# A change to a kernel

A Trainium2 kernel in raw Bass. Each change is traced through the code before it is run; then its result is given, and at the end why.

## The inputs

From the reference program:

~~~python
kernel_name = 'mk_adaln_attn_ffn_d1_seqx_r8_6bf23b'
~~~

The reference program's inputs, by name, type and shape:

~~~text
x: float32 [2, 512, 128]
cond_8: float32 [2, 8]
L0_cond_W_up: float32 [8, 256, 128]
L0_cond_b_up: float32 [8, 256]
L0_cond_W_gate: float32 [8, 256, 128]
L0_cond_b_gate: float32 [8, 256]
L0_cond_W_down: float32 [8, 128, 256]
L0_cond_b_down: float32 [8, 128]
L0_attn_Wq: float32 [128, 128]
L0_attn_bq: float32 [128]
L0_attn_Wk: float32 [128, 128]
L0_attn_bk: float32 [128]
L0_attn_Wv: float32 [128, 128]
L0_attn_bv: float32 [128]
L0_attn_Wo: float32 [128, 128]
L0_attn_bo: float32 [128]
L0_attn_conv_w: float32 [16, 16, 3]
L0_attn_conv_b: float32 [16]
L0_cond2_W_base: float32 [128, 128]
L0_cond2_b_base: float32 [128]
L0_cond2_As: float32 [8, 16, 128]
L0_cond2_Bs: float32 [8, 128, 16]
L0_ffn_wg: float32 [128, 8]
L0_ffn_w1: float32 [8, 128, 512]
L0_ffn_b1: float32 [8, 512]
L0_ffn_w2: float32 [8, 512, 128]
L0_ffn_b2: float32 [8, 128]
~~~

## The kernel

This version passes the check below. Parts that the changes do not touch are left out, as marked.

~~~python
import numpy as np
import concourse.bass as bass
from concourse import mybir
from contextlib import ExitStack
B, S, C = 2, 512, 128
H, DH, TAPS = 16, 8, 3
E, HE, HID = 8, 256, 512
T = B * S
NT = T // 128
QT = S // 128
G = 4
NG = H // G
U = G * QT
RING = 8
AHEAD = 4
TURN = 10
AT_PE = {(0, 10): 0, (0, 12): 3, (0, 14): 2, (1, 1): 6, (1, 3): 1, (1, 6): 7, (NG - 1, 10): 4, (NG - 1, 13): 5}
AT_ACT = {(0, 11): 0, (0, 14): 3, (0, 15): 2, (1, 7): 7, (NG - 1, 11): 4, (NG - 1, 14): 5}
AT_DVE = {(0, 13): 3, (1, 2): 6, (1, 4): 1, (1, 5): 7, (1, 6): 13, (1, 9): 8, (NG - 1, 10): 9, (NG - 1, 12): 10,
          (NG - 1, 14): 5}
CAP = T // E
VW = 32
NJ = HID // 128
BQ, BK, BO, BB, CW = 0, 1, 2, 3, 4
CB = CW + H * TAPS
B1 = CB + H
WG = B1 + E * NJ
LW = WG + E
BV = LW + B
NCOLS = BV + C
WU, EB = 0, HE
WGT = EB + 5
WD = WGT + HE
EW = WD + 2 * C
ID, TRI, IO8, IP, IOTA = 0, 128, 256, 264, 272
NCONST = IOTA + E * CAP
def build(nc, cond, wexp, xT, wqkvo, lora, cols, b2row, w1, w2, consts, out, swap):
    f32, f32r = mybir.dt.float32, mybir.dt.float32r
    u32 = mybir.dt.uint32
    ALU, ACT, AX = mybir.AluOpType, mybir.ActivationFunctionType, mybir.AxisListType
    with ExitStack() as ctx:
        def sb(name, shape, dt=f32):
            return ctx.enter_context(nc.sbuf_tensor(name, shape, dt))
        def sem(name):
            return ctx.enter_context(nc.semaphore(name))
        banks = [ctx.enter_context(nc.psum_tensor(n, [128, 512], f32))
                 for n in ("sc0", "sc1", "sc2", "sc3", "tp0", "tp1", "pvbank", "misc")]
        SC, TP, PV, MISC = banks[0:4], banks[4:6], banks[6], banks[7]
        FRONT = [banks[0:4], banks[4:8]]
# ... lines 50 to 73 left out
        RAW = sb("RAW", [128, S])
# ... lines 75 to 78 left out
        V = sb("V", [128, B, QT, H, DH])
# ... lines 80 to 91 left out
        PT = sb("PT", [128, 16 * S])
        rec = sb("rec", [128, QT, 2, G // 2])
        O = sb("O", [128, QT, C])
        OT = sb("OT", [128, S])
        q32 = [RAW, OT]
        x1T, zT = yT[:, 0, :], yT[:, 1, :]
        X1 = sb("X1", [128, NT, C])
        Zh = sb("Zh", [128, NT, C], f32r)
        Zl = sb("Zl", [128, NT, C], f32r)
        lg = sb("lg", [128, QT, E])
        es = sb("es", [128, QT, E])
# ... lines 103 to 108 left out
        SR = sb("SR", [128, T])
        D = sb("D", [128, NT, T], f32r)
        EOh, EOl = Zh, Zl
        flat = PT[:, :]
        half, cross_words = 8 * S, 4 * QT * 96
        PTA = flat[:, 0:half].rearrange("p (g k c) -> p g k c", g=G, k=QT)
        PTB = flat[:, half:half + 2 * cross_words].rearrange("p (w i k c) -> p w i k c", w=2, k=QT, i=4)
        PTC = flat[:, half + 2 * cross_words:16 * S].rearrange("p (w k c) -> p w k c", w=2, k=QT)
        staging = w2s[:, :, :, :].rearrange("p e j c -> p (e j c)")
        TB = staging[:, 0:2 * cross_words].rearrange("p (w i k c) -> p w i k c", w=2, k=QT, i=4)
        PTX = staging[:, cross_words:cross_words + 2048].rearrange("p (h k c) -> p h k c", h=2, k=QT)
        Ub = [[flat[:, (4 * b + i) * 512:(4 * b + i + 1) * 512] for i in range(2)] for b in range(B)]
        Tb = [[flat[:, (4 * b + 2 + i) * 512:(4 * b + 3 + i) * 512] for i in range(2)] for b in range(B)]
        Sb_ = [[flat[:, 4096 + (4 * b + i) * 512:4096 + (4 * b + i + 1) * 512] for i in range(2)] for b in range(B)]
        Hb = [[flat[:, 4096 + (4 * b + 2 + i) * 512:4096 + (4 * b + 3 + i) * 512] for i in range(2)] for b in range(B)]
        DT = flat[:, 0:1024]
        HT = [flat[:, 1024 + 512 * i:1536 + 512 * i].rearrange("p (j s) -> p j s", j=NJ) for i in range(2)]
        CT = flat[:, 2048:3072]
        OUT = flat[:, 3072:4096].rearrange("p (t m) -> p t m", t=NT)
        COMB = [[t[:, i, :] for t in (Qh, Ql, Kh, Kl) for i in range(2)],
                [D[:, e, 0:S] for e in range(E)]]
        EO = [ta, tc_]
        STAGE_BANK = [[MISC] * 8, [TP[0], SC[2], SC[3], TP[1], MISC, PV, SC[2], TP[0]]]
        names = """spare cond cmax cidx up0 up1 down0 down1 xt0 xt1 wq lora cols b2 w1 w2 cst outd
            hb bsc ones kpad vpad wefmm wefe
            mlp ut sm hm ymm yev qmm kmm vmm qev qhi qlo kev vev
            cw ac d kc hi lo sc mx ex tp tpx eva evx tb tm0 tm1 ts0 ts1 vst pv raw
            otr rcp on o2t ote wo x1 xtr xte zmm zte ztr zhi zlo lgm nl nla nr msk cum rt wfm wft wgm wge wpm wpe
            slt wze dg srm sre disp0 dsp dtea dted onr k0 kl0 eo hmm heva hevd eom eoh eol dt2
            cmb cte ftr fo""".split()
        s = {n: sem("s_" + n) for n in names}
        block = ctx.enter_context(nc.Block())
        def last_pair(b, g, u):
            return b == B - 1 and isinstance(g, int) and g == NG - 1 and u >= U // 2
        def by_blocks(b, g, u):
            return u % 8 in (0, 2, 4) and not last_pair(b, g, u)
        def by_pe(b, g, u):
            at = u % 8
            return 10 * (NG * b + g) + 5 * (u // 8) + (at // 2 if at % 2 == 0 or at < 7 or last_pair(b, g, u) else 4)
        def nth_blocks(b, g, u):
            return 6 * (NG * b + g) + 3 * (u // 8) + u % 8 // 2
        @block.sync
        def _(sp):
            sp.dma_start(condS[:, :], cond).then_inc(s["cond"], 16)
# ... lines 153 to 164 left out
            def cross(pair, w, gi):
                sp.wait_ge(s["tb"], 3 * pair + 3)
                sp.wait_ge(s["pv"], pair)
                sp.dma_start(swap[:, w, :, :], TB[:, w, :, :, :].rearrange("p i k c -> p i (k c)"))\
                    .then_inc(s[f"ts{w}"], 16)
                sp.wait_ge(s[f"ts{w}"], 16 * gi + 16)
                by_source = swap.rearrange("(i p) w j n -> p w j i n", i=4)
                for j in range(4):
                    sp.dma_start(PTB[32 * j:32 * j + 32, w, :, :, :].rearrange("p i k c -> p i (k c)"),
                                 by_source[:, w, j, :, :]).then_inc(s[f"tm{w}"], 16)
# ... lines 175 to 186 left out
        def _(pool):
# ... lines 188 to 194 left out
            def fetch_taps(hd, o, n):
                src = col[:, CW + TAPS * o:CW + TAPS * (o + 1)] if isinstance(o, int) else \
                    col[:, bass.ds(CW + TAPS * o, TAPS)]
                if not isinstance(hd, int) or hd > 1:
                    pool.wait_ge(s["d"], hd - 1)
                pool.tensor_copy(cwS[:, n, :], src).then_inc(s["cw"], 1)
            def low_half(hd, n):
                pool.wait_ge(s["cw"], hd + 2)
                pool.wait_ge(s["hi"], hd + 1)
                pool.tensor_tensor(Kl[:, n, :], kc[:, n, :], Kh[:, n, :].bitcast(f32), ALU.subtract)\
                    .then_inc(s["lo"], 1)
            def outer_taps(hd, b, n):
                pool.tensor_scalar(ta[:, :], Kp[:, b, 0:S], cwS[:, n, 0:1], 1.0, ALU.mult, ALU.mult)\
                    .then_inc(s["ac"], 1)
                pool.tensor_scalar(tc_[:, :], Kp[:, b, 2:S + 2], cwS[:, n, 2:3], 1.0, ALU.mult, ALU.mult)\
                    .then_inc(s["ac"], 1)
                pool.wait_ge(s["ac"], 2 * hd)
                if not isinstance(hd, int) or hd >= 2:
                    pool.wait_ge(s["kc"], hd - 1)
                pool.tensor_tensor(td[:, n, :], ta[:, :], tc_[:, :], ALU.add).then_inc(s["d"], 1)
# ... lines 215 to 226 left out
            def group(b, g):
                for j in range(G):
# ... lines 229 to 231 left out
                    if isinstance(g, int) and hd + 4 >= B * H:
# ... lines 233 to 236 left out
                        continue
                    fetch_taps(hd + 4, o - H if over else o, j % 2)
                    low_half(hd + 2, j % 2)
                    outer_taps(hd + 4, b + 1 if over else b, j % 2)
# ... lines 241 to 245 left out
        def _(act):
# ... lines 247 to 260 left out
            def y(b):
                act.wait_ge(s["ymm"], b + 1)
                act.activation(yT[:, b, :], FRONT[b][0][:, :], ACT.Identity, bias=we[:, b, EB + 4:EB + 5])\
                    .then_inc(s["yev"], 1)
            def keys(b):
                act.wait_ge(s["kmm"], b + 1)
                act.activation(Kp[:, b, 1:S + 1], FRONT[b][1][:, :], ACT.Identity, bias=col[:, BK:BK + 1])\
                    .then_inc(s["kev"], 1)
            def high_queries(b):
                act.wait_ge(s["qev"], b + 1)
                act.activation(Qh[:, b, :], q32[b][:, :], ACT.Copy).then_inc(s["qhi"], 1)
            def high_first(hd):
                act.wait_ge(s["kc"], hd + 1)
                act.activation(Kh[:, hd, :], kc[:, hd, :], ACT.Copy).then_inc(s["hi"], 1)
# ... lines 275 to 281 left out
            def high_half(hd, n):
                act.wait_ge(s["kc"], hd + 1)
                act.wait_ge(s["sc"], QT * (hd - 1))
                act.activation(Kh[:, n, :], kc[:, n, :], ACT.Copy).then_inc(s["hi"], 1)
            def exp(n, k):
                act.wait_ge(s["mx"], n + 2)
                act.activation(Pb[:, k, :], Pb[:, k, :], ACT.Exp, bias=nbias[:, k:k + 1], scale=-1.0)\
                    .then_inc(s["ex"], 1)
            def stage_values(b, g):
                act.wait_ge(s["pv"], 2 * (NG * b + g) + 1)
                src = V[:, b, :, bass.ds(G * g, G), :] if not isinstance(g, int) else \
                    V[:, b, :, G * g:G * g + G, :]
                act.activation(Vst[:, :, :, 0:DH], src, ACT.Copy).then_inc(s["vst"], 1)
            def after(b, k):
                tiles = slice(QT * b, QT * (b + 1))
                bank = STAGE_BANK[b][k]
                by_token = bank[:, :].rearrange("p (t m) -> p t m", t=QT)
                if k == 0:
                    act.wait_ge(s["o2t"], b + 1)
                    act.activation(OT[:, :], bank[:, :], ACT.Copy).then_inc(s["ote"], 1)
                elif k == 2:
                    act.wait_ge(s["zmm"], b + 1)
                    act.activation(zT, bank[:, :], ACT.Identity, bias=bz[:, b:b + 1]).then_inc(s["zte"], 1)
                elif k == 3:
                    act.wait_ge(s["nl"], b + 1)
                    act.activation(es[:, :, :], lg[:, :, :], ACT.Exp).then_inc(s["nla"], 1)
                elif k == 4:
                    act.wait_ge(s["xtr"], b + 1)
                    act.activation(X1[:, tiles, :], by_token, ACT.Copy).then_inc(s["xte"], 1)
                elif k == 5:
                    act.wait_ge(s["ztr"], b + 1)
                    act.activation(Zh[:, tiles, :], by_token, ACT.Copy).then_inc(s["zhi"], 1)
                elif k == 7:
                    act.wait_ge(s["srm"], b + 1)
                    act.activation(SR[:, S * b:S * (b + 1)], bank[:, :], ACT.Copy).then_inc(s["sre"], 1)
            def unit(b, g, u):
                n = U * (NG * b + g) + u
                hd = H * b + G * g + u // QT
                if b == 1 and isinstance(g, int) and (g, u) in AT_ACT:
                    after(0, AT_ACT[g, u])
                if u % 2 == 1 or u % 8 == 6 and not last_pair(b, g, u):
                    nth = by_pe(b, g, u)
                    bank = TP[1 if last_pair(b, g, u) else by_pe(0, 0, u) % 2]
                    half_tile = u % QT // 2
                    dst = PTA[:, u // QT % G, :, half_tile * 128:(half_tile + 1) * 128] if u % 2 else \
                        PTC[:, u // 8, :, :]
                    act.wait_ge(s["tp"], nth + 2)
                    act.activation(dst, bank[:, :].rearrange("p (k q) -> p k q", k=QT), ACT.Copy)\
                        .then_inc(s["eva"], 1)
                if not isinstance(g, int) or n + AHEAD < U * NG * B:
                    exp(n + AHEAD, (u + AHEAD) % RING)
                if u % QT == 3 and (not isinstance(g, int) or hd + 3 < B * H):
                    high_half(hd + 3, (u // QT + 1) % 2)
                if u == 9:
                    stage_values(b, g)
            for k in range(AHEAD):
                exp(k, k)
            high_half(2, 0)
            for u in range(TURN):
                if u == 2:
                    high_queries(1)
                elif u == 9:
                    act.wait_ge(s["vev"], B)
                    act.wait_ge(s["vpad"], 2)
                unit(0, 0, u)
            act.wait_ge(s["ones"], 1)
            act.wait_ge(s["cst"], 16)
            act.activation(ones_r[:, :], ones[:, :], ACT.Copy).then_inc(s["onr"], 1)
            act.activation(tri_r[:, :], cst[:, TRI:TRI + 128], ACT.Copy).then_inc(s["onr"], 1)
            with act.Fori(0, NG - 1) as g:
                for u in range(TURN, U + TURN):
                    unit(0, g + u // U, u % U)
            for u in range(TURN, U):
                unit(0, NG - 1, u)
            for u in range(NG * U):
                unit(1, u // U, u % U)
            for k in (0, 2, 3, 4, 5):
                after(1, k)
            act.wait_ge(s["dsp"], 1)
            act.activation(DT[:, 0:512], SC[0][:, :], ACT.Copy).then_inc(s["dtea"], 1)
            def hidden(e):
                act.wait_ge(s["hmm"], e + 1)
                if e >= 2:
                    act.wait_ge(s["eom"], e - 1)
                for j in range(NJ):
                    act.activation(HT[0][:, j, :], SC[2][:, j * 128:(j + 1) * 128], ACT.Relu,
                                   bias=col[:, B1 + NJ * e + j:B1 + NJ * e + j + 1]).then_inc(s["heva"], 1)
            after(1, 7)
            hidden(0)
            for e in range(E):
                if e % 2 == 1 and e + 1 < E:
                    hidden(e + 1)
                act.wait_ge(s["eo"], e + 1)
                act.activation(EOh[:, e, :], EO[e % 2][:, 0:C], ACT.Copy).then_inc(s["eoh"], 1)
            for i in range(NT // 2):
                act.wait_ge(s["cmb"], 1 + i // 2)
                act.activation(CT[:, i * 256:(i + 1) * 256], (PV, MISC)[i // 2][:, i % 2 * 256:(i % 2 + 1) * 256],
                               ACT.Copy).then_inc(s["cte"], 1)
        @block.vector
        def _(dve):
            dve.memset(nbias[:, 0:1], 0.0)
            dve.memset(nbias[:, 1:2], 0.0).then_inc(s["raw"], 1)
            dve.memset(nbias[:, 2:3], 0.0).then_inc(s["mx"], 1)
            dve.memset(nbias[:, 3:4], 0.0).then_inc(s["on"], 1)
            dve.memset(spare[:, 0:2], 0.0).then_inc(s["spare"], 1)
            dve.wait_ge(s["cond"], 16)
            for b in range(B):
                dve.max(cmax[:, 8 * b:8 * b + 8], condS[:, E * b:E * b + E]).then_inc(s["cmax"], 1)
            for b in range(B):
                dve.wait_ge(s["cmax"], b + 1)
# ... lines 392 to 398 left out
            for b in range(B):
                dve.wait_ge(s[f"up{b}"], 16)
                dve.tensor_scalar(hb[:, b, :], we[:, b, EB:EB + 2], 0.5, None, ALU.mult).then_inc(s["hb"], 1)
                dve.wait_ge(s["wefmm"], B)
                dve.tensor_tensor(weff[:, b, :], MISC[:, b * C:(b + 1) * C], lo_w[:, 2, :], ALU.add)\
                    .then_inc(s["wefe"], 1)
            def middle_tap(hd, b, o, n):
                at = CW + TAPS * o + 1
                w = col[:, at:at + 1] if isinstance(o, int) else col[:, bass.ds(at, 1)]
                dve.wait_ge(s["d"], hd)
                if not isinstance(hd, int) or hd > 2:
                    dve.wait_ge(s["lo"], hd - 2)
                elif hd == 2:
                    dve.wait_ge(s["kl0"], 1)
                dve.scalar_tensor_tensor(kc[:, n, :], Kp[:, b, 1:S + 1], w, td[:, n, :], ALU.mult, ALU.add)\
                    .then_inc(s["kc"], 1)
# ... lines 415 to 424 left out
            def queries(b):
                dve.wait_ge(s["qmm"], b + 1)
                dve.tensor_scalar(q32[b][:, :], FRONT[b][2][:, :], col[:, BQ:BQ + 1], -float(DH) ** -0.5,
                                  ALU.add, ALU.mult).then_inc(s["qev"], 1)
            def low_queries(b):
                dve.wait_ge(s["qhi"], b + 1)
                dve.tensor_tensor(Ql[:, b, :], q32[b][:, :], Qh[:, b, :].bitcast(f32), ALU.subtract)\
                    .then_inc(s["qlo"], 1)
            def values(b):
                dve.wait_ge(s["vmm"], b + 1)
                bv = col[:, BV:BV + C].rearrange("p (a c) -> p a c", a=1).broadcast_to([128, QT, C])
                dve.tensor_tensor(V[:, b, :, :, :].rearrange("p k h d -> p k (h d)"),
                                  FRONT[b][3][:, :].rearrange("p (k c) -> p k c", k=QT), bv, ALU.add)\
                    .then_inc(s["vev"], 1)
            def first_head():
                dve.wait_ge(s["kev"], 1)
                dve.wait_ge(s["kpad"], 2 * B)
                dve.tensor_scalar(kw[:, :], Kp[:, 0, 0:S], col[:, CW:CW + 1], None, ALU.mult).then_inc(s["k0"], 1)
                queries(0)
                dve.wait_ge(s["k0"], 1)
                dve.scalar_tensor_tensor(kv[:, :], Kp[:, 0, 2:S + 2], col[:, CW + 2:CW + 3], kw[:, :],
                                         ALU.mult, ALU.add).then_inc(s["k0"], 1)
                dve.wait_ge(s["k0"], 2)
                dve.scalar_tensor_tensor(kc[:, 0, :], Kp[:, 0, 1:S + 1], col[:, CW + 1:CW + 2], kv[:, :],
                                         ALU.mult, ALU.add).then_inc(s["kc"], 1)
# ... lines 450 to 455 left out
            def maximum(n, k, o):
                cb = col[:, CB + o:CB + o + 1] if isinstance(o, int) else col[:, bass.ds(CB + o, 1)]
                dve.wait_ge(s["sc"], n + 1)
                dve.tensor_scalar(Pb[:, k, :], SC[k % 4][:, :], cb, None, ALU.subtract, ALU.min,
                                  accum_out=nbias[:, k:k + 1]).then_inc(s["mx"], 1)
            def raw_out(b, g):
                dve.wait_ge(s["pv"], 2 * (NG * b + g) + 1)
                dve.wait_ge(s["otr"], NG * b + g)
                dve.tensor_copy(RAW[:, :], PV[:, :]).then_inc(s["raw"], 1)
            def normalise(b, g):
                dve.wait_ge(s["otr"], NG * b + g + 1)
                t = MISC[:, :].rearrange("p (i t j w) -> p t i j w", i=2, t=QT, j=2)
                dve.reciprocal(rec[:, :, :, :], t[:, :, :, :, DH]).then_inc(s["rcp"], 1)
                dve.wait_ge(s["rcp"], NG * b + g)
                if isinstance(g, int):
                    at = (g - 1) % NG * G * DH
                    dst = O[:, :, at:at + G * DH]
                else:
                    dst = O[:, :, bass.ds(G * DH * (g - 1), G * DH)]
                for i in range(2):
# ... lines 476 to 478 left out
            def over_experts(a):
                return a.rearrange("p (t a) -> p t a", a=1).broadcast_to([128, QT, E])
            io8 = cst[:, IO8:IO8 + E].rearrange("p (a e) -> p a e", a=1).broadcast_to([128, QT, E])
            lmax, ssum, gmax, idx, pos, s1 = (r1[:, i, :] for i in range(6))
            def after(b, k):
                tiles = slice(QT * b, QT * (b + 1))
                bank = MISC if k > 7 else STAGE_BANK[b][k]
                n = [9 * b + {6: 4, 13: 7}.get(k, 0)]
                def step(ins):
                    n[0] += 1
                    ins.then_inc(s["nr"], 1)
                    dve.wait_ge(s["nr"], n[0])
                if k == 1:
                    dve.wait_ge(s["wo"], b + 1)
                    dve.scalar_tensor_tensor(x1T, bank[:, :], col[:, BO:BO + 1], xTs[:, S * b:S * (b + 1)],
                                             ALU.add, ALU.add).then_inc(s["x1"], 1)
                elif k == 5:
                    dve.wait_ge(s["zhi"], b + 1)
                    dve.tensor_tensor(Zl[:, tiles, :], bank[:, :].rearrange("p (t m) -> p t m", t=QT),
                                      Zh[:, tiles, :].bitcast(f32), ALU.subtract).then_inc(s["zlo"], 1)
                elif k == 3:
                    L = bank[:, 0:QT * E].rearrange("p (t e) -> p t e", e=E)
                    dve.wait_ge(s["lgm"], b + 1)
                    step(dve.tensor_reduce(lmax, L, AX.X, ALU.max))
                    step(dve.tensor_tensor(eq[:, :, :], L, over_experts(lmax), ALU.is_equal))
                    step(dve.scalar_tensor_tensor(eq[:, :, :], eq[:, :, :], -float(E), io8, ALU.mult, ALU.add))
                    step(dve.tensor_reduce(idx, eq[:, :, :], AX.X, ALU.min))
                    dve.scalar_tensor_tensor(mask[:, tiles, :], io8, -float(E), over_experts(idx),
                                             ALU.add, ALU.is_equal).then_inc(s["msk"], 1)
                    dve.tensor_tensor(lg[:, :, :], L, over_experts(lmax), ALU.subtract).then_inc(s["nl"], 1)
                elif k == 6:
                    dve.wait_ge(s["cum"], b + 1)
                    cum = bank[:, 64:64 + QT * E].rearrange("p (t e) -> p t e", e=E)
                    step(dve.tensor_tensor(eq[:, :, :], cum, mask[:, tiles, :].bitcast(f32), ALU.mult))
                    step(dve.tensor_reduce(pos, eq[:, :, :], AX.X, ALU.add))
                    step(dve.scalar_tensor_tensor(s1, idx, float(CAP), pos, ALU.mult, ALU.add))
                    dve.scalar_tensor_tensor(slot[:, tiles], pos, float(CAP), s1, ALU.is_le, ALU.mult)\
                        .then_inc(s["slt"], 1)
                elif k == 13:
                    dve.wait_ge(s["nla"], b + 1)
                    step(dve.tensor_reduce(ssum, es[:, :, :], AX.X, ALU.add))
                    step(dve.reciprocal(gmax, ssum))
                    dve.scalar_tensor_tensor(gval[:, tiles], pos, float(CAP), gmax, ALU.is_le, ALU.mult)\
                        .then_inc(s["rt"], 1)
                elif k == 7:
                    dve.wait_ge(s["slt"], b + 1)
                    per_token = slot[:, tiles].rearrange("p (q a) -> p q a", a=1).broadcast_to([128, QT, 128])
                    dve.tensor_tensor(diag[:, :, :], ident.rearrange("p (a c) -> p a c", a=1)
                                      .broadcast_to([128, QT, 128]), per_token, ALU.mult).then_inc(s["dg"], 1)
                elif k in (8, 9, 10, 11):
                    t = QT * b + k - 8
                    dve.wait_ge(s["slt"], b + 1)
                    dve.tensor_scalar(D[:, t, :], cst[:, IOTA:IOTA + T], slot[:, t:t + 1], None, ALU.is_equal)\
                        .then_inc(s["disp0"], 1)
            def weights(k):
                at = MISC[:, B * C + B:B * C + B + B * E].rearrange("p (b e) -> p b e", e=E)
                if k == 0:
                    dve.wait_ge(s["wfm"], 1)
                    dve.tensor_copy(weffT[:, :, :], MISC[:, 0:B * C].rearrange("p (b m) -> p b m", b=B))\
                        .then_inc(s["wft"], 1)
                elif k == 1:
                    dve.wait_ge(s["wgm"], 1)
                    dve.tensor_copy(wz[:, :, :], MISC[:, 0:B * C].rearrange("p (b m) -> p b m", b=B))\
                        .then_inc(s["wze"], 1)
                    dve.tensor_scalar(bz[:, :], MISC[:, B * C:B * C + B], col[:, BB:BB + 1], None, ALU.add)\
                        .then_inc(s["wze"], 1)
                    dve.tensor_copy(weffg, at).then_inc(s["wge"], 1)
                    dve.wait_ge(s["wze"], 2)
                    for b in range(B):
                        dve.tensor_scalar(bzg[:, b, :], col[:, WG:WG + E], bz[:, b:b + 1], None, ALU.mult)\
                            .then_inc(s["wge"], 1)
                else:
                    dve.wait_ge(s["wpm"], 1)
                    dve.tensor_copy(wzg, at).then_inc(s["wpe"], 1)
            def unit(b, g, u):
                n = U * (NG * b + g) + u
                m, j = u + AHEAD, u // QT
                if not (isinstance(g, int) and b + g == 0):
                    if u == 8:
                        raw_out(b, g)
                    elif u == 9:
                        normalise(b, g)
                if b == 1 and isinstance(g, int) and (g, u) in AT_DVE:
                    after(0, AT_DVE[g, u])
                if not isinstance(g, int) or n + AHEAD < U * NG * B:
                    over = isinstance(g, int) and G * g + m // QT >= H
                    if not isinstance(g, int) or n >= 4:
                        gone = (b, g, u - 4) if u >= 4 else (b, g - 1, u + U - 4)
                        if by_blocks(*gone):
                            dve.wait_ge(s["tb"], nth_blocks(*gone) + 1)
                        elif last_pair(*gone) and u % 2 == 0:
                            dve.wait_ge(s["tpx"], (u - 4 - U // 2) // 2 + 1)
                        else:
                            dve.wait_ge(s["tp"], by_pe(*gone) + 2)
                    maximum(n + AHEAD, m % RING, G * g + m // QT - (H if over else 0))
                half_tile, w = u % QT // 2, u // (2 * QT)
                if last_pair(b, g, u) and u % 2 == 0:
                    dve.wait_ge(s["tpx"], (u - U // 2) // 2 + 1)
                    if u == U // 2:
                        dve.wait_ge(s["ts1"], 16 * (B * NG - 1))
                    dve.tensor_copy(PTX[:, j % 2, :, half_tile * 128:(half_tile + 1) * 128],
                                    TP[0][:, :].rearrange("p (k q) -> p k q", k=QT))\
                        .then_inc(s["evx"], 1)
                elif by_blocks(b, g, u):
                    if u % (2 * QT) == 0 and (not isinstance(g, int) or b + g > 0):
                        dve.wait_ge(s[f"ts{w}"], 16 * (NG * b + g))
                    dve.wait_ge(s["ex"], n + 2)
                    at = 64 * (j % 2) + 32 * half_tile
                    dve.transpose(TB[:, w, :, :, at:at + 32].rearrange("p i k c -> p k i c"),
                                  Pb[:, u % RING, :].rearrange("p (k i c) -> p k i c", i=4, c=32)).then_inc(s["tb"], 1)
                if u % QT == 2 and (not isinstance(g, int) or H * b + G * g + j + 3 < B * H):
                    over = isinstance(g, int) and G * g + j + 3 >= H
                    middle_tap(H * b + G * g + j + 3, b + 1 if over else b,
                               G * g + j + 3 - (H if over else 0), (j + 1) % 2)
            for k in range(AHEAD):
                maximum(k, k, 0)
# ... lines 595 to 608 left out
                    unit(0, g + u // U, u % U)
            for u in range(TURN, 2 * U):
                unit(0, NG - 2 + u // U, u % U)
            dve.wait_ge(s["cst"], 16)
            for u in range(NG * U):
                unit(1, u // U, u % U)
            def spread(e, b):
                dve.tensor_scalar(COMB[b][e], SR[:, S * b:S * (b + 1)], cst[:, IP + e:IP + e + 1],
                                  None, ALU.is_equal).then_inc(s["dt2"], 1)
            dve.wait_ge(s["pv"], 4 * NG + 1)
            dve.wait_ge(s["otr"], B * NG)
            dve.tensor_copy(RAW[:, 0:384], PV[:, 0:384]).then_inc(s["raw"], 1)
            dve.wait_ge(s["pv"], 4 * NG + 2)
            dve.tensor_copy(RAW[:, 384:512], SC[3][:, 0:128]).then_inc(s["raw"], 1)
            dve.wait_ge(s["sre"], 1)
            spread(0, 0)
            spread(1, 0)
            normalise(1, NG)
            after(0, 11)
            for e in range(2, 6):
                spread(e, 0)
            for k in (3, 1, 5, 6, 8, 9, 10, 11, 7, 13):
                after(1, k)
            spread(6, 0)
            spread(7, 0)
            dve.wait_ge(s["dsp"], 2)
            dve.tensor_copy(DT[:, 512:1024], SC[1][:, :]).then_inc(s["dted"], 1)
            dve.wait_ge(s["b2"], 16)
            for e in range(E):
                if e % 2 == 0:
                    dve.wait_ge(s["hmm"], e + 2)
                    if e >= 2:
                        dve.wait_ge(s["eom"], e)
                    for j in range(NJ):
                        at = B1 + NJ * (e + 1) + j
                        dve.tensor_scalar(HT[1][:, j, :], SC[3][:, j * 128:(j + 1) * 128],
                                          col[:, at:at + 1], 0.0, ALU.add, ALU.max).then_inc(s["hevd"], 1)
                if e == 0:
                    dve.wait_ge(s["sre"], 2)
                spread(e, 1)
                dve.wait_ge(s["eom"], e + 1)
                if e >= 2:
                    dve.wait_ge(s["eoh"], e - 1)
                    dve.wait_ge(s["eol"], e - 1)
                dve.tensor_tensor(EO[e % 2][:, 0:C], TP[e % 2][:, 0:C], b2s[:, e * C:(e + 1) * C], ALU.add)\
                    .then_inc(s["eo"], 1)
                dve.wait_ge(s["eoh"], e + 1)
                dve.tensor_tensor(EOl[:, e, :], EO[e % 2][:, 0:C], EOh[:, e, :].bitcast(f32), ALU.subtract)\
                    .then_inc(s["eol"], 1)
            for t in range(NT):
                dve.wait_ge(s["ftr"], t // 2 + 1)
                dve.scalar_tensor_tensor(OUT[:, t, :], SC[t // 2][:, t % 2 * 128:(t % 2 + 1) * 128],
                                         gval[:, t:t + 1], X1[:, t, :], ALU.mult, ALU.add).then_inc(s["fo"], 1)
        @block.tensor
        def _(pe):
            def keep_busy(bank, n):
                for _ in range(n):
                    pe.matmul(bank[:, 0:128], ones[:, :], ones[:, :], start=True, stop=True)
            pe.wait_ge(s["ones"], 1)
            keep_busy(SC[0], 10)
            pe.wait_ge(s["lora"], 16)
            for b in range(B):
                pe.wait_ge(s["bsc"], b + 1)
                pe.matmul(MISC[:, b * C:(b + 1) * C], lo_w[:, 0, :], bs[:, b, :], start=True, stop=True)\
                    .then_inc(s["wefmm"], 1)
            for b in range(B):
# ... lines 675 to 685 left out
            def gated(b):
                pe.wait_ge(s["ut"], 4 * b + 2)
                for i in range(2):
                    pe.wait_ge(s["hm"], 2 * b + i + 1)
                    mm = pe.matmul(FRONT[b][0][:, :], we[:, b, WD + i * C:WD + (i + 1) * C], Hb[b][i],
                                   start=(i == 0), stop=(i == 1))
                mm.then_inc(s["ymm"], 1)
            def project(b):
                bank = FRONT[b]
                pe.wait_ge(s["yev"], b + 1)
                pe.matmul(bank[1][:, :], wq[:, 1, :], yT[:, b, :], start=True, stop=True).then_inc(s["kmm"], 1)
                pe.matmul(bank[2][:, :], wq[:, 0, :], yT[:, b, :], start=True, stop=True).then_inc(s["qmm"], 1)
                for k in range(QT):
                    mm = pe.matmul(bank[3][:, k * 128:(k + 1) * 128], yT[:, b, k * 128:(k + 1) * 128], wq[:, 2, :],
                                   start=True, stop=True)
                mm.then_inc(s["vmm"], 1)
# ... lines 702 to 705 left out
            def scores(n, hd, b, u):
                k, q = u % 4, u % QT
                qh, ql = Qh[:, b, q * 128:(q + 1) * 128], Ql[:, b, q * 128:(q + 1) * 128]
                h2 = (u // QT) % 2
                if q == 0:
                    pe.wait_ge(s["hi"], hd + 1)
                    pe.wait_ge(s["lo"], hd)
                pe.wait_ge(s["mx"], n - 2)
                pe.matmul(SC[k][:, :], ql, Kh[:, h2, :], start=True, stop=False)
                pe.matmul(SC[k][:, :], qh, Kl[:, h2, :], start=False, stop=False)
                pe.matmul(SC[k][:, :], qh, Kh[:, h2, :], start=False, stop=True).then_inc(s["sc"], 1)
            def outputs(pair, w, gi):
                pe.wait_ge(s["eva"], 5 * pair + 6)
# ... lines 719 to 722 left out
                for k in range(QT):
                    for f in range(2):
                        for i in range(2):
                            at = 32 * (2 * f + i)
                            bank, v = PV[at:at + VW, 256 * w:256 * w + 256], Vst[:, k, 2 * w + i, :]
                            ends = dict(start=(k == 0), stop=(k == QT - 1))
                            if f:
                                mm = pe.matmul(bank, v, PTA[:, 2 * w + i, k, :], **ends)
                            elif i == 0:
                                pe.matmul(bank, v, PTB[:, w, :, k, 0:64].rearrange("p i (t c) -> p t i c", t=2), **ends)
                            else:
                                t = k // 2
                                for kk in (2 * k % QT, 2 * k % QT + 1):
                                    x = PTC[:, w, kk, :] if t else PTB[:, w, :, kk, 64:96]
                                    pe.matmul(bank[:, 128 * t:128 * t + 128], Vst[:, kk, 2 * w + i, :], x,
                                              start=(kk == 0), stop=(kk == QT - 1))
                mm.then_inc(s["pv"], 1)
            def last_outputs(l):
                bank = (PV[:, 256:384], SC[3][:, 0:128])[l]
                pe.wait_ge(s["evx"], 3 + l)
                pe.wait_ge(s["eva"], 10 * B * NG - 1 + l)
                for k in range(QT):
                    for f in range(2):
                        for i in range(2):
                            at = 32 * (2 * f + i)
                            x = (PTX[:, i, k], PTA[:, 2 + i, k])[f][:, 128 * l:128 * l + 128]
                            mm = pe.matmul(bank[at:at + VW, :], Vst[:, k, 2 + i, :], x,
                                           start=(k == 0), stop=(k == QT - 1))
                mm.then_inc(s["pv"], 1)
            def turn(bank, src, name):
                for q in range(QT):
                    mm = pe.transpose(bank[:, q * 128:(q + 1) * 128], src(q), ident)
                mm.then_inc(s[name], 1)
            def by_token(b, g):
                pe.wait_ge(s["on"], 2 * (NG * b + g) - 1)
                if b and not isinstance(g, int):
                    pe.wait_ge(s["sre"], 1)
                elif b:
                    pe.wait_ge(s["sre" if g else "wze"], 1 if g else 2)
                pe.wait_ge(s["vev"], B)
                pe.wait_ge(s["raw"], NG * b + g + 1)
                turn(MISC, lambda j: RAW[:, j * 128:(j + 1) * 128], "otr")
            def project_x(b):
                if b == 0:
                    pe.wait_ge(s["ote"], b + 1)
                pe.matmul(STAGE_BANK[b][2][:, :], weff[:, b, :], xTs[:, S * b:S * (b + 1)], start=True, stop=False)
            def gate_inputs(b):
                bank = STAGE_BANK[b][3]
                if b == 0:
                    pe.wait_ge(s["on"], 2 * NG + 1)
                    pe.wait_ge(s["wge"], B + 1)
                    pe.wait_ge(s["wpe"], 1)
                pe.matmul(bank[:, 0:QT * E].rearrange("p (t e) -> p t e", e=E), ones[:, :],
                          bzg[:, b:b + 1, :].broadcast_to([128, QT, E]), start=True, stop=False)
                for q in range(QT):
                    pe.matmul(bank[:, q * E:(q + 1) * E], xTs[:, S * b + q * 128:S * b + (q + 1) * 128],
                              weffg[:, b, :], start=False, stop=False)
            def earlier_tiles(at):
                for p in range(QT):
                    pe.matmul(at, ones_r[:, :], mask[:, p:p + 1, :].broadcast_to([128, QT, E]),
                              start=(p == 0), stop=False)
            def weights(k):
                at = MISC[:, B * C + B:B * C + B + B * E].rearrange("p (b e) -> p b e", e=E)
                if k == 0:
                    pe.wait_ge(s["vev"], B)
                    for i in range(B):
                        mm = pe.transpose(MISC[:, i * C:(i + 1) * C], weff[:, i, :], ident)
                    mm.then_inc(s["wfm"], 1)
                elif k == 1:
                    pe.wait_ge(s["wft"], 1)
                    for i in range(B):
                        pe.matmul(MISC[:, i * C:(i + 1) * C], wq[:, 4, :], weff[:, i, :], start=True, stop=True)
                        pe.matmul(MISC[:, B * C + i:B * C + i + 1], weff[:, i, :], col[:, BO:BO + 1],
                                  start=True, stop=True)
                        mm = pe.matmul(at[:, i, :], weffT[:, i, :], col[:, WG:WG + E], start=True, stop=True)
                    mm.then_inc(s["wgm"], 1)
                else:
                    pe.wait_ge(s["wge"], B + 1)
                    for i in range(B):
                        mm = pe.matmul(at[:, i, :], wq[:, 4, :], weffg[:, i, :], start=True, stop=True)
                    mm.then_inc(s["wpm"], 1)
            def after(b, k):
                bank = MISC if k > 7 else STAGE_BANK[b][k]
                if k == 0:
                    pe.wait_ge(s["on"], 2 * NG * (b + 1) + 1)
                    turn(bank, lambda q: O[:, q, :], "o2t")
                elif k == 1:
                    if b == 0:
                        pe.wait_ge(s["slt"], 1)
                    pe.wait_ge(s["ote"], b + 1)
                    pe.matmul(bank[:, :], wq[:, 3, :], OT[:, :], start=True, stop=True).then_inc(s["wo"], 1)
                elif k == 2:
                    if b == 0:
                        pe.wait_ge(s["nl"], 1)
                        project_x(b)
                    pe.wait_ge(s["ote"], b + 1)
                    pe.wait_ge(s["wze"], 2)
                    pe.matmul(bank[:, :], wz[:, b, :], OT[:, :], start=False, stop=True).then_inc(s["zmm"], 1)
                elif k == 3:
                    pe.wait_ge(s["ote"], b + 1)
                    if b == 0:
                        gate_inputs(b)
                    for q in range(QT):
                        mm = pe.matmul(bank[:, q * E:(q + 1) * E], OT[:, q * 128:(q + 1) * 128], wzg[:, b, :],
                                       start=False, stop=(q == QT - 1))
                    mm.then_inc(s["lgm"], 1)
                elif k == 4:
                    pe.wait_ge(s["x1"], b + 1)
                    if b == 0:
                        pe.wait_ge(s["on"], 2 * (2 * NG - 1) + 1)
                    turn(bank, lambda q: x1T[:, q * 128:(q + 1) * 128], "xtr")
                elif k == 5:
                    if b == 0:
                        pe.wait_ge(s["xte"], 1)
                    pe.wait_ge(s["zte"], b + 1)
                    turn(bank, lambda q: zT[:, q * 128:(q + 1) * 128], "ztr")
                elif k == 6:
                    at = bank[:, 64:64 + QT * E].rearrange("p (t e) -> p t e", e=E)
                    pe.wait_ge(s["zte"], b + 1)
                    if b == 0:
                        pe.wait_ge(s["onr"], 2)
                    else:
                        earlier_tiles(at)
                    pe.wait_ge(s["msk"], b + 1)
                    mm = pe.matmul(at, tri_r[:, :], mask[:, QT * b:QT * (b + 1), :], start=(b == 0), stop=False)
                    for p in range(QT * b, QT * (b + 1) - 1):
                        first = p + 1 - QT * b
                        mm = pe.matmul(at[:, first:, :], ones_r[:, :],
                                       mask[:, p:p + 1, :].broadcast_to([128, QT - first, E]),
                                       start=False, stop=(p == QT * (b + 1) - 2))
                    mm.then_inc(s["cum"], 1)
                elif k == 7:
                    pe.wait_ge(s["dg"], b + 1)
                    pe.wait_ge(s["x1"], b + 1)
                    pe.matmul(bank[:, :], ones_r[:, :], diag[:, :, :], start=True, stop=True).then_inc(s["srm"], 1)
            def unit(b, g, u):
                gi = NG * b + g
                n, m = U * gi + u, u + AHEAD
                if not isinstance(g, int) or n + AHEAD < U * NG * B:
                    over = isinstance(g, int) and G * g + m // QT >= H
                    scores(n + AHEAD, H * b + G * g + m // QT, b + 1 if over else b, m)
                if not by_blocks(b, g, u):
                    pe.wait_ge(s["ex"], n + 2)
                    nth = by_pe(b, g, u)
                    if last_pair(b, g, u):
                        bank = TP[u % 2]
                        if u % 2 == 0 and u > U // 2:
                            pe.wait_ge(s["evx"], (u - U // 2) // 2)
                        else:
                            pe.wait_ge(s["eva"], nth + 1)
                    else:
                        bank = TP[by_pe(0, 0, u) % 2]
                        if not isinstance(g, int) or nth > 0:
                            pe.wait_ge(s["eva"], nth)
                    for k in range(QT):
                        mm = pe.transpose(bank[:, k * 128:(k + 1) * 128],
                                          Pb[:, u % RING, k * 128:(k + 1) * 128], ident)
                    mm.then_inc(s["tpx" if last_pair(b, g, u) and u % 2 == 0 else "tp"], 1)
                if u == U // 2 - 1 and not (isinstance(g, int) and b + g == 0):
                    outputs(2 * gi - 1, 1, gi - 1)
                elif u == U - 1:
                    outputs(2 * gi, 0, gi)
                if u == 8 and not (isinstance(g, int) and b + g == 0):
                    by_token(b, g)
                if b == 1 and isinstance(g, int) and (g, u) in AT_PE:
                    after(0, AT_PE[g, u])
            pe.wait_ge(s["qhi"], 1)
            pe.wait_ge(s["qlo"], 1)
            pe.wait_ge(s["hi"], 1)
            pe.wait_ge(s["kl0"], 1)
            for k in range(AHEAD):
                if k == AHEAD - 1:
                    pe.wait_ge(s["vev"], 1)
                qh, ql = Qh[:, 0, k * 128:(k + 1) * 128], Ql[:, 0, k * 128:(k + 1) * 128]
                pe.matmul(SC[k][:, :], ql, Kh[:, 0, :], start=True, stop=False)
                pe.matmul(SC[k][:, :], qh, Kl[:, 0, :], start=False, stop=False)
                pe.matmul(SC[k][:, :], qh, Kh[:, 0, :], start=False, stop=True).then_inc(s["sc"], 1)
            pe.wait_ge(s["cst"], 16)
            pe.transpose(TP[0][:, 0:128], ones[:, :], ident).then_inc(s["tp"], 1)
            pe.transpose(TP[0][:, 128:256], ones[:, :], ident).then_inc(s["pv"], 1)
            pe.transpose(TP[0][:, 256:384], ones[:, :], ident).then_inc(s["otr"], 1)
            pe.wait_ge(s["kev"], B)
            for u in range(TURN):
                unit(0, 0, u)
                if u in (5, 7, 9):
                    weights((u - 5) // 2)
            pe.wait_ge(s["qev"], B)
            with pe.Fori(0, NG - 1) as g:
                for u in range(TURN, U + TURN):
                    unit(0, g + u // U, u % U)
            pe.wait_ge(s["qhi"], B)
            pe.wait_ge(s["qlo"], B)
            for u in range(TURN, U):
                unit(0, NG - 1, u)
            for u in range(NG * U):
                unit(1, u // U, u % U)
            last_outputs(0)
            def dispatch(t, h):
                pe.wait_ge(s["disp0"], t + 1)
                pe.matmul(SC[h][:, :], Zl[:, t, :], D[:, t, 512 * h:512 * (h + 1)], start=(t == 0), stop=False)
                mm = pe.matmul(SC[h][:, :], Zh[:, t, :], D[:, t, 512 * h:512 * (h + 1)],
                               start=False, stop=(t == NT - 1))
                if t == NT - 1:
                    mm.then_inc(s["dsp"], 1)
            pe.wait_ge(s["mx"], U * NG * B + 1)
            pe.wait_ge(s["zlo"], 1)
            dispatch(0, 0)
            dispatch(0, 1)
            last_outputs(1)
            pe.wait_ge(s["on"], 2 * B * NG - 1)
            for i in range(QT):
                pe.wait_ge(s["raw"], B * NG + (1 if i < QT - 1 else 2))
                mm = pe.transpose(MISC[:, i * 128:(i + 1) * 128], RAW[:, i * 128:(i + 1) * 128], ident)
            mm.then_inc(s["otr"], 1)
            dispatch(1, 0)
            dispatch(1, 1)
            after(1, 0)
            project_x(1)
            gate_inputs(1)
            for k in (3, 2, 1, 4, 5):
                after(1, k)
            dispatch(2, 0)
            dispatch(2, 1)
            keep_busy(TP[0], 4)
            after(1, 6)
            dispatch(3, 0)
            dispatch(3, 1)
            keep_busy(TP[0], 3)
            for t in range(QT, NT):
                for h in range(2):
                    dispatch(t, h)
            after(1, 7)
            def up(e):
                pe.wait_ge(s["dtea" if e < E // 2 else "dted"], 1)
                if e >= 2:
                    pe.wait_ge(s[("heva", "hevd")[e % 2]], NJ * (e // 2))
                for j in range(NJ):
                    mm = pe.matmul(SC[2 + e % 2][:, j * 128:(j + 1) * 128], w1s[:, e, j * 128:(j + 1) * 128],
                                   DT[:, e * CAP:(e + 1) * CAP], start=True, stop=True)
                mm.then_inc(s["hmm"], 1)
            def down(e):
                if e >= 2:
                    pe.wait_ge(s["eol"], e - 1)
                bank = TP[e % 2][:, 0:C]
                for j in range(NJ):
                    pe.wait_ge(s[("heva", "hevd")[e % 2]], NJ * (e // 2) + j + 1)
                    mm = pe.matmul(bank, HT[e % 2][:, j, :], w2s[:, e, j, :], start=(j == 0), stop=(j == NJ - 1))
                mm.then_inc(s["eom"], 1)
            def combine(e):
                pe.wait_ge(s["eol"], e + 1)
                pe.wait_ge(s["dt2"], E + e + 1)
                for b, bank in enumerate((PV, MISC)):
                    m = COMB[b][e]
                    pe.matmul(bank[:, :], EOl[:, e, :], m, start=(e == 0), stop=False)
                    mm = pe.matmul(bank[:, :], EOh[:, e, :], m, start=False, stop=(e == E - 1))
                    if e == E - 1:
                        mm.then_inc(s["cmb"], 1)
            pe.wait_ge(s["w1"], 16)
            pe.wait_ge(s["w2"], 16)
            up(0)
            up(1)
            pe.wait_ge(s["sre"], B)
            for e in range(E):
                down(e)
                if e + 2 < E:
                    up(e + 2)
                if e:
                    combine(e - 1)
            combine(E - 1)
            for i in range(NT // 2):
                pe.wait_ge(s["cte"], i + 1)
                for t in range(2 * i, 2 * i + 2):
                    mm = pe.transpose(SC[i][:, t % 2 * 128:(t % 2 + 1) * 128], CT[:, t * 128:(t + 1) * 128], ident)
                mm.then_inc(s["ftr"], 1)
def kernel(**a):
    import concourse.bacc as bacc
    from concourse.bass_utils import run_bass_kernel_spmd
    a = {k: np.asarray(v) for k, v in a.items()}
    f = np.float32
    p = "L0_cond_"
    parts = [a[p + "W_up"].transpose(0, 2, 1),
             a[p + "b_up"].reshape(E, 2, 128).transpose(0, 2, 1),
             a[p + "b_gate"].reshape(E, 2, 128).transpose(0, 2, 1),
# ... lines 1006 to 1035 left out
    arrays = {"in_" + k: np.ascontiguousarray(v) for k, v in arrays.items()}
    nc = bacc.Bacc("TRN2", target_bir_lowering=False, num_devices=1)
    args = [nc.dram_tensor(k, v.shape, mybir.dt.from_np(v.dtype), kind="ExternalInput").ap()
            for k, v in arrays.items()]
    out = nc.dram_tensor("out", (T, C), mybir.dt.float32, kind="ExternalOutput").ap()
    swap = nc.dram_tensor("swap", (128, 2, 4, 384), mybir.dt.float32, kind="Internal").ap()
# ... lines 1042 to 1045 left out
~~~

## The check

Each version is built for the chip and then run in the instruction-level simulator with its race detector on. The run must end, and the outputs must be finite and agree with the reference within bounds. A version can fail by a data race, a semaphore race, a deadlock, NaN or inf, wrong values, a read of memory that it has not written, or a refusal by the build. The simulator fills memory that was never written with NaN and refuses most reads of bytes that still belong to an earlier tile.

## Change 1, to the kernel above

~~~diff
--- before.py
+++ after.py
@@ -128,7 +128,7 @@
         COMB = [[t[:, i, :] for t in (Qh, Ql, Kh, Kl) for i in range(2)],
                 [D[:, e, 0:S] for e in range(E)]]
         EO = [ta, tc_]
-        STAGE_BANK = [[MISC] * 8, [TP[0], SC[2], SC[3], TP[1], MISC, PV, SC[2], TP[0]]]
+        STAGE_BANK = [[MISC] * 8, [TP[0], TP[1], SC[3], TP[1], MISC, PV, MISC, SC[0]]]
         names = """spare cond cmax cidx up0 up1 down0 down1 xt0 xt1 wq lora cols b2 w1 w2 cst outd
             hb bsc ones kpad vpad wefmm wefe
             mlp ut sm hm ymm yev qmm kmm vmm qev qhi qlo kev vev
@@ -355,7 +355,7 @@
                 unit(0, NG - 1, u)
             for u in range(NG * U):
                 unit(1, u // U, u % U)
-            for k in (0, 2, 3, 4, 5):
+            for k in (0, 2, 3, 5):
                 after(1, k)
             act.wait_ge(s["dsp"], 1)
             act.activation(DT[:, 0:512], SC[0][:, :], ACT.Copy).then_inc(s["dtea"], 1)
@@ -366,8 +366,9 @@
                 for j in range(NJ):
                     act.activation(HT[0][:, j, :], SC[2][:, j * 128:(j + 1) * 128], ACT.Relu,
                                    bias=col[:, B1 + NJ * e + j:B1 + NJ * e + j + 1]).then_inc(s["heva"], 1)
+            hidden(0)
             after(1, 7)
-            hidden(0)
+            after(1, 4)
             for e in range(E):
                 if e % 2 == 1 and e + 1 < E:
                     hidden(e + 1)
@@ -627,12 +628,14 @@
             after(0, 11)
             for e in range(2, 6):
                 spread(e, 0)
-            for k in (3, 1, 5, 6, 8, 9, 10, 11, 7, 13):
+            for k in (3, 6, 8, 5, 9, 10, 11):
+                after(1, k)
+            dve.wait_ge(s["dsp"], 2)
+            dve.tensor_copy(DT[:, 512:1024], SC[1][:, :]).then_inc(s["dted"], 1)
+            for k in (1, 7, 13):
                 after(1, k)
             spread(6, 0)
             spread(7, 0)
-            dve.wait_ge(s["dsp"], 2)
-            dve.tensor_copy(DT[:, 512:1024], SC[1][:, :]).then_inc(s["dted"], 1)
             dve.wait_ge(s["b2"], 16)
             for e in range(E):
                 if e % 2 == 0:
@@ -807,8 +810,7 @@
                     pe.wait_ge(s["on"], 2 * NG * (b + 1) + 1)
                     turn(bank, lambda q: O[:, q, :], "o2t")
                 elif k == 1:
-                    if b == 0:
-                        pe.wait_ge(s["slt"], 1)
+                    pe.wait_ge(s["slt"] if b == 0 else s["nl"], b + 1)
                     pe.wait_ge(s["ote"], b + 1)
                     pe.matmul(bank[:, :], wq[:, 3, :], OT[:, :], start=True, stop=True).then_inc(s["wo"], 1)
                 elif k == 2:
@@ -830,6 +832,8 @@
                     pe.wait_ge(s["x1"], b + 1)
                     if b == 0:
                         pe.wait_ge(s["on"], 2 * (2 * NG - 1) + 1)
+                    else:
+                        pe.wait_ge(s["slt"], 2)
                     turn(bank, lambda q: x1T[:, q * 128:(q + 1) * 128], "xtr")
                 elif k == 5:
                     if b == 0:
@@ -838,8 +842,8 @@
                     turn(bank, lambda q: zT[:, q * 128:(q + 1) * 128], "ztr")
                 elif k == 6:
                     at = bank[:, 64:64 + QT * E].rearrange("p (t e) -> p t e", e=E)
-                    pe.wait_ge(s["zte"], b + 1)
                     if b == 0:
+                        pe.wait_ge(s["zte"], 1)
                         pe.wait_ge(s["onr"], 2)
                     else:
                         earlier_tiles(at)
@@ -919,8 +923,10 @@
             last_outputs(0)
             def dispatch(t, h):
                 pe.wait_ge(s["disp0"], t + 1)
-                pe.matmul(SC[h][:, :], Zl[:, t, :], D[:, t, 512 * h:512 * (h + 1)], start=(t == 0), stop=False)
-                mm = pe.matmul(SC[h][:, :], Zh[:, t, :], D[:, t, 512 * h:512 * (h + 1)],
+                pe.wait_ge(s["zhi"], t // QT + 1)
+                pe.matmul(SC[h][:, :], Zh[:, t, :], D[:, t, 512 * h:512 * (h + 1)], start=(t == 0), stop=False)
+                pe.wait_ge(s["zlo"], t // QT + 1)
+                mm = pe.matmul(SC[h][:, :], Zl[:, t, :], D[:, t, 512 * h:512 * (h + 1)],
                                start=False, stop=(t == NT - 1))
                 if t == NT - 1:
                     mm.then_inc(s["dsp"], 1)
@@ -929,29 +935,28 @@
             dispatch(0, 0)
             dispatch(0, 1)
             last_outputs(1)
+            gate_inputs(1)
             pe.wait_ge(s["on"], 2 * B * NG - 1)
             for i in range(QT):
                 pe.wait_ge(s["raw"], B * NG + (1 if i < QT - 1 else 2))
                 mm = pe.transpose(MISC[:, i * 128:(i + 1) * 128], RAW[:, i * 128:(i + 1) * 128], ident)
             mm.then_inc(s["otr"], 1)
+            project_x(1)
+            after(1, 0)
             dispatch(1, 0)
+            after(1, 3)
+            after(1, 2)
             dispatch(1, 1)
-            after(1, 0)
-            project_x(1)
-            gate_inputs(1)
-            for k in (3, 2, 1, 4, 5):
-                after(1, k)
+            after(1, 6)
             dispatch(2, 0)
+            after(1, 5)
             dispatch(2, 1)
-            keep_busy(TP[0], 4)
-            after(1, 6)
             dispatch(3, 0)
             dispatch(3, 1)
-            keep_busy(TP[0], 3)
+            after(1, 1)
             for t in range(QT, NT):
                 for h in range(2):
                     dispatch(t, h)
-            after(1, 7)
             def up(e):
                 pe.wait_ge(s["dtea" if e < E // 2 else "dted"], 1)
                 if e >= 2:
@@ -981,7 +986,8 @@
             pe.wait_ge(s["w2"], 16)
             up(0)
             up(1)
-            pe.wait_ge(s["sre"], B)
+            after(1, 7)
+            after(1, 4)
             for e in range(E):
                 down(e)
                 if e + 2 < E:
~~~

### Trace

1. The diff in order.
 - `STAGE_BANK[1]`: k=1 SC[2]→TP[1], k=6 SC[2]→MISC, k=7 TP[0]→SC[0].
 - ACT: `after(1,4)` leaves the early list; the order becomes `hidden(0)`, `after(1,7)`, `after(1,4)`.
 - DVE: order 3,6,8,5,9,10,11, then the `dsp` wait and the DT copy, then 1,7,13.
 - PE k=1: for b=1 a wait `nl`≥2. PE k=4: for b=1 a wait `slt`≥2. PE k=6: the `zte` wait goes for b=1.
 - `dispatch`: Zh before Zl, with waits on `zhi` and `zlo`.
 - PE tail reordered, both `keep_busy(TP[0])` calls removed, `after(1,7)` and `after(1,4)` put after `up(1)`, `sre`≥B wait removed.

2. TP[1], `gate_inputs(1)` moved ahead of the RAW transposes. Can ACT still be reading TP[1]? The last ACT reads are u=9,11,13,15 of the last pair. `last_outputs(1)` waits `eva` ≥ 10·8−1+1 = 80. Printed increments are 15 halves × 5 + 4 = 79. The constant in `outputs` (5·pair+6 for five evacuations) shows a base of one, so 80 means all are done. `bzg` was covered by the earlier `wge`≥3 in `gate_inputs(0)`. The bank is free.

3. The TP[1] group stays open from `gate_inputs(1)` (start=True over 32 columns) to `after(1,3)` (start=False). Does anything clear its bits between? PE issues RAW transposes to MISC, `project_x(1)` to SC[3], `after(1,0)` to TP[0], and `dispatch(1,0)` to SC[0]. None enters TP[1]. The SC[3] group from `project_x(1)` to `after(1,2)` sees only TP[0], SC[0] and TP[1] writes between, so it survives as well.

4. SC[3] before `project_x(1)`: DVE reads `SC[3][:, 0:128]` into RAW and raises `raw` to the second value. The transpose at i=3 waits `raw` ≥ B*NG+2 before `project_x(1)` issues.

5. TP[0] for `after(1,0)`: DVE's PTX copies from TP[0] number four (u=8,10,12,14), and `last_outputs(1)` waited `evx`≥4. The next user is `down(0)`. ACT's OT copy raised `ote` to 2, which PE waited for in `after(1,3)`. The removed `sre` wait guarded k=7's old place in TP[0]; k=7 no longer lives there.

6. TP[1] again, k=1. DVE's reads of the logits end with the `lg` subtraction that raises `nl`; PE waits `nl`≥2 before writing. DVE then reads x1 from TP[1] under `wo`≥2 and raises `x1` to 2. `down(1)` overwrites TP[1] later, after PE waited `x1`≥2 in `after(1,7)`.

7. MISC, k=6 at columns 64:96. Could `normalise(1, NG)` still be reading? PE waited `on` ≥ 2·4·2+1 = 17 in `after(1,0)`; with base 1 and two per call, 17 is the eighth call. Part of `normalise` is left out, but the counts used throughout (`2*gi+1`) agree. `earlier_tiles` starts the group with p=0, using mask tiles 0..3 and `ones_r`, both waited for in `after(0,6)`. Tiles 4..7 wait `msk`≥2. The dropped `zte` wait guarded nothing that k=6 reads or writes.

8. MISC, k=4. DVE's read of `cum` precedes `slt`=2, and PE waits `slt`≥2 and `x1`≥2. The next writer is `combine(0)`, which waits `eol`≥1. DVE's `eol` comes after `eoh`≥1, and ACT issues that EOh after `after(1,4)`; ScalarE's queue is strict FIFO as the Trainium skill's PSUM page has it, and the increment rides a later engine instruction. That chain also orders X1 before the final DVE reads.

9. SC[0], k=7. ACT copies it to DT and raises `dtea`; `up(0)` waits `dtea`≥1 before `after(1,7)`. The next writer is the final transpose into `SC[0]`, behind `cte`, whose ACT copies follow the SR copy. SC[1] is read by DVE only after `dsp`≥2 and not rewritten until far later, after `cte`≥2.

10. SC[2] no longer has k=1 or k=6. `up(0)` writes it after `mx` ≥ U*NG*B+1. SC[3] is written by `up(1)`; ACT's zT read raised `zte` to 2, waited for in PE's `after(1,5)`. PV for k=5: the RAW copy of PV was waited for through `raw`; ACT reads PV, then DVE reads after `zhi`≥2, so those reads do not overlap.

11. Dispatch. For t=0..3 `zhi`≥1 and `zlo`≥1; for t=4..7 both ≥2. The start flag now sits on the Zh matmul, the first issued for t=0; the stop is on the second. Every later matmul accumulates. The interleaved stage work writes neither SC[0] nor SC[1] until dispatch ends. Summation order changes only in rounding.

12. Deadlock on the DVE side. After 3 (`lgm`=2) come 6 (`cum`=2), 8, and 5 (`zhi`=2). PE issues `after(1,3)`, `after(1,2)`, `dispatch(1,1)`, `after(1,6)`, `dispatch(2,0)`, `after(1,5)`. ACT runs 0,2,3,5, needing `zmm`, `nl`, `ztr`. PE's k=5 needs only `zte`=2. `dispatch(3,0)` needs `disp0`≥4, given by `after(0,11)`, ahead of these. Dispatches 4..7 need `disp0` 5..8, `zhi` and `zlo`, all issued by DVE before its `dsp`≥2 wait. PE's `after(1,1)` needs `nl` and `ote` only. No cycle.

13. The second half. ACT: `dsp`≥1, `dtea`, `hidden(0)` on `hmm`≥1. PE: `up(0)`, `up(1)`, then `dg`≥2 and `x1`≥2, which DVE gives after `dsp`=2 without needing `sre`. `srm`=2 frees ACT's SR copy; `xtr`=2 frees `after(1,4)`. DVE at e=0 waits `hmm`≥2 then `sre`≥2. PE's `down(0)` waits `heva`, already raised. One open point: `w1`/`w2` waits now precede `after(1,7)`; the DMA issue lines are left out, so whether they depend on it cannot be read. No printed line suggests it.

14. The `nr` counter: b=1 gives 9..13 for k=3, 13..16 for k=6, 16..18 for k=13. The new order 3,6,…,13 keeps this. `pos`, `idx`, `es` are not rewritten between. `diag` is rewritten after `sre`≥1, which followed PE's read.

15. SBUF lifetimes. OT is read late by k=1 and nobody rewrites it. x1T (`yT[:,0]`) is written after `wo`=2, behind PE's older reads. D is overwritten by `spread(e,1)` only after `dsp`≥2. DT's second half follows the same wait.

16. The riskiest access is k=4 in MISC against `combine(0)`, closed by `eoh`→`eol`; second is the early gate group in TP[1], closed by `eva`≥80. No fault was found; the forecast is a pass, with small doubt from the unseen DMA lines.

Verdict before the run: it passes the check (chance of passing: 88 in 100).

### Result

The version passed the check. It also gave the right result on a Trainium2 chip.

## Why change 1 passed

A near version failed with a data race:

~~~text
PsumBankConflict: PSUM bank conflict (core 0): PE WRITE(tp1) and the earlier DVE READ(tp1) both use PSUM bank 5, partitions 0-31, and nothing orders them: the earlier instruction is DVE instruction #313 and engine PE is only synchronized with DVE instructions through #312.
Prior Instruction I-1944 : DVE TensorTensor out=[dt.float32@lg_set:[[32, 128], [1, 32]]] in=[dt.float32@tp1_set:[[512, 128], [1, 32]], dt.float32@r1_set:[[28, 128], [1, 4], [0, 8]]] op=AluOpType.subtract  update:S[s_nl]++1
[cut]
~~~

From that version to this one:

~~~diff
--- before.py
+++ after.py
@@ -811,6 +811,5 @@
                     turn(bank, lambda q: O[:, q, :], "o2t")
                 elif k == 1:
-                    if b == 0:
-                        pe.wait_ge(s["slt"], 1)
+                    pe.wait_ge(s["slt"] if b == 0 else s["nl"], b + 1)
                     pe.wait_ge(s["ote"], b + 1)
                     pe.matmul(bank[:, :], wq[:, 3, :], OT[:, :], start=True, stop=True).then_inc(s["wo"], 1)
@@ -834,4 +833,6 @@
                     if b == 0:
                         pe.wait_ge(s["on"], 2 * (2 * NG - 1) + 1)
+                    else:
+                        pe.wait_ge(s["slt"], 2)
                     turn(bank, lambda q: x1T[:, q * 128:(q + 1) * 128], "xtr")
                 elif k == 5:
@@ -923,6 +924,8 @@
             def dispatch(t, h):
                 pe.wait_ge(s["disp0"], t + 1)
-                pe.matmul(SC[h][:, :], Zl[:, t, :], D[:, t, 512 * h:512 * (h + 1)], start=(t == 0), stop=False)
-                mm = pe.matmul(SC[h][:, :], Zh[:, t, :], D[:, t, 512 * h:512 * (h + 1)],
+                pe.wait_ge(s["zhi"], t // QT + 1)
+                pe.matmul(SC[h][:, :], Zh[:, t, :], D[:, t, 512 * h:512 * (h + 1)], start=(t == 0), stop=False)
+                pe.wait_ge(s["zlo"], t // QT + 1)
+                mm = pe.matmul(SC[h][:, :], Zl[:, t, :], D[:, t, 512 * h:512 * (h + 1)],
                                start=False, stop=(t == NT - 1))
                 if t == NT - 1:
~~~

The easiest place to break is bank TP[1]. `gate_inputs(1)` and `after(1,3)` build the batch 1 logits there, as before the change, and `after(1,1)` now writes the attention projection over the whole bank. DVE's last read of the logits is `dve.tensor_tensor(lg[:, :, :], L, over_experts(lmax), ALU.subtract).then_inc(s["nl"], 1)`. The line that keeps the write behind it is `pe.wait_ge(s["slt"] if b == 0 else s["nl"], b + 1)`, which for b=1 waits for `nl` ≥ 2.

The near version had only the b == 0 wait. Its message names this pair: PE WRITE(tp1) against DVE's subtract from tp1, the instruction that updates `s_nl`. PE was ordered with DVE through #312 only. The code explains that number: `after(1,6)` waits `msk` ≥ 2, and the mask instruction stands just before the subtract. The `ote` wait orders PE with ACT's OT copy, not with this read.

The deciding rule is that a PSUM bank may not be written by one engine while another can still be reading it. It comes from the message and from the Trainium skill's PSUM page, which gives a hardware error for two engines on one bank and quadrant. This version's pass in the simulator and its right result on a chip are both reported; the near version on a chip is not run.

The trace in hindsight. The forecast was right. Step 6 decided it: DVE's logits reads end with the subtraction that raises `nl`, and PE waits `nl`≥2 before writing TP[1]. Step 16 ranked that pair below MISC against `combine(0)` and the early gate group, though the near version broke exactly there.

Step 13 is false in "`down(0)` waits `heva`, already raised": before `down(0)` PE waits `dg` and `x1`, neither of which follows ACT's `hidden(0)`, so `heva` 1 to 4 may still be pending. ACT reaches them without help from `down(0)`, so there is no cycle.

Step 12 is loose in "all issued by DVE": ACT raises `zhi`. DVE's `after(1,5)` waits for `zhi` ≥ 2 before its `dsp` wait, so the conclusion holds.

Step 2 inferred the starting count of `eva`, and step 7 the two `on` increments in each call of `normalise`, because the lines that set them are left out. The starting count of `on` is printed, in the memset of `nbias[:, 3:4]`. The result agrees with both inferences and removes the doubt over the `w1`/`w2` waits.

To carry over. When a stage is moved to a PSUM bank that another stage of the same tail uses, find the last read of the earlier contents and check that the writer waits, directly or through another engine, on that instruction's own semaphore or on an increment that rides a later engine instruction of the same engine, since a wait on the instruction just before it (`msk` here) leaves the last read unordered.
